# A change to a kernel

A Trainium2 kernel in raw Bass. Each change is traced through the code before it is run; then its result is given, and at the end why.

## The inputs

The reference program's inputs, by name, type and shape:

~~~text
x: float32 [8, 512, 1024]
cond_2048: float32 [8, 1024]
L0_cond_Wq: float32 [16, 512, 32]
L0_cond_Wk: float32 [16, 512, 32]
L0_cond_Wv: float32 [16, 512, 32]
L0_cond_Wo: float32 [512, 512]
L1_cond_coupling: float32 [1024, 1024]
L1_cond_bias: float32 [1024]
~~~

## The kernel

This version passes the check below. Parts that the changes do not touch are left out, as marked.

~~~python
import concourse.bass as bass
from concourse import mybir
from contextlib import ExitStack
import struct
F32 = mybir.dt.float32
F16 = mybir.dt.float16
I32 = mybir.dt.int32
ALU = mybir.AluOpType
ACT = mybir.ActivationFunctionType
AX = mybir.AxisListType
P = 128
B = 8
T = 512
N = 1024
NC = N // P
KT = T // P
DK = 32
VROW = 2 * DK
COLS = NC * B
BANK = 512
NBANK = 8
HALVES = N // BANK
TILES = BANK // P
MASKED = -1e30
DT, EPS, ALPHA, BETA, CLAMP = 0.01, 0.08, 0.7, 0.8, 20.0
SHIFT = ALPHA / BETA
STAGES = 4
STEPS = T
RISE = DT / 2 * EPS
STEP = [DT / 2, DT / 2, DT, DT / 6]
THIRD = 5592405 / 2 ** 24
G1 = [1 - BETA * RISE, 1.0, 0.0]
G2 = [1 - BETA * RISE * G1[0], -BETA * RISE * G1[1], 1.0]
G3 = [1 - 2 * BETA * RISE * G2[0], -2 * BETA * RISE * G2[1], -2 * BETA * RISE * G2[2]]
P_SUM = [(k == 0) + 2 * G1[k] + 2 * G2[k] + G3[k] for k in range(3)]
Q_SUM = [-DT * RISE * G2[0], 1 - DT * RISE * G2[1], 2 - DT * RISE * G2[2]]
def single(x):
    return struct.unpack("f", struct.pack("f", x))[0]
CURVE = single(-STEP[3] / 3)
OFFSET = single((STEP[3] + THIRD) / CURVE)
Q_STEP = [single(THIRD * Q_SUM[1]), single(Q_SUM[2] / Q_SUM[1])]
Q_KEPT = 1 - THIRD - Q_STEP[0] * Q_STEP[1] - (CURVE * OFFSET - STEP[3] - THIRD)
P_ALL = 1 + P_SUM[2]
CHUNKS = [(0, 3), (3, 8)]
NCH = len(CHUNKS)
ORDER = [(0, 0), (0, 1), (1, 0), (1, 1)]
PARTS = 2
FIRST, REST = range(PARTS)
SQ = 32
STRIPS = P // SQ
ROWS = PARTS * B
PE_STAGES = 2
UNROLLED = 2
TANH_EXP = 12
TANH_SCALE = 2.0 ** TANH_EXP
COUP_EXP = 14
UNIT_EXP = TANH_EXP + COUP_EXP
FORECASTS = [1.0, 1.5, 2.0]
DRIVE_LOADS = 8
MATRICES = 4
FILLED = MATRICES + 8
STORE_STEPS = 32
def build(nc, x, x_pt, cond, cond_p, wq, wk, wv, wo, coupling_t, bias_p, out_pt):
    ctx = ExitStack()
    with ctx:
        def sb(name, shape, dt=F32):
            return ctx.enter_context(nc.sbuf_tensor(name, shape, dt))
        def sem(name):
            return ctx.enter_context(nc.semaphore(name))
# ... lines 70 to 74 left out
        xb = sb("xb", [P, KT, N])
# ... lines 76 to 105 left out
        def state():
            first = next(states)
            return xb_cols[:, first:first + COLS]
# ... lines 109 to 111 left out
        bounds = units[:, 8:12]
        q_st = [state() for s in range(STAGES)]
# ... lines 114 to 117 left out
        cubic = state()
        base = state()
        z = state()
        z2 = state()
        z3 = state()
        z_first_part = state()
# ... lines 124 to 127 left out
        p_st = state()
        p_raw = state()
        bias_b = state()
        drive_b = [state() for k in range(2)]
        drive_p = state()
        g0 = state()
        y = state()
        y_less = state()
        q_share = state()
        rise = state()
        q_sum = [state() for k in range(3)]
        p_sum = [state() for k in range(4)]
        z_rest = state()
        ps = ctx.enter_context(nc.psum_tensor("ps", [P, NBANK, BANK], F32))
        score_ps = [ps[:, 0:2, :].rearrange("p a n -> p (a n)"), ps[:, 2:4, :].rearrange("p a n -> p (a n)")]
# ... lines 143 to 165 left out
        coup_low = sem("coup_low")
        setup = sem("setup")
        qkv_done = sem("qkv_done")
        q_ready = sem("q_ready")
# ... lines 170 to 183 left out
        out_done = sem("out_done")
        out_added = sem("out_added")
        product_done = [sem(f"product_done{j}") for j in range(NCH)]
        product_turned = [sem(f"product_turned{j}") for j in range(NCH)]
        q_next = [sem(f"q_next{j}") for j in range(NCH)]
        tanh_ready = [sem(f"tanh_ready{j}") for j in range(NCH)]
        first_ready = [sem(f"first_ready{j}") for j in range(NCH)]
        rest_ready = [sem(f"rest_ready{j}") for j in range(NCH)]
        start_ready = sem("start_ready")
        start_done = sem("start_done")
        start_turned = sem("start_turned")
        forecast_ready = sem("forecast_ready")
        hat_ready = sem("hat_ready")
        square_ready = sem("square_ready")
        cubic_ready = sem("cubic_ready")
        base_ready = sem("base_ready")
        z_ready = sem("z_ready")
        z_rest_ready = sem("z_rest_ready")
        p_ready = sem("p_ready")
        q_share_ready = sem("q_share_ready")
        clipped = sem("clipped")
        traced = sem("traced")
        drive_p_ready = sem("drive_p_ready")
        def cols(t, blocks):
            return t[:, B * blocks[0]:B * blocks[1]]
        def by_block(t, blocks):
            return cols(t, blocks).rearrange("p (c b) -> p c b", b=B)
        def product(stage, j):
            w = CHUNKS[j][1] - CHUNKS[j][0]
            return ps[:, NCH * (stage % 2) + j, 0:w * SQ]
        def turned_sum(j, part):
            return turned_sums[:, CHUNKS[j][0]:CHUNKS[j][1], B * part:B * (part + 1)]
        def first_sums():
            return turned_sums[:, :, B * FIRST:B * (FIRST + 1)]
        def all_blocks(t):
            return t.rearrange("p (c b) -> p c b", b=B)
        def tanh_part(parity, j, part):
            return tanh_parts[:, parity, CHUNKS[j][0]:CHUNKS[j][1], B * part:B * (part + 1)]
        def coup_stage(c):
            first = T - (NC - c) * N // COLS
            return steps[:, first:first + N // COLS, :].rearrange("p t c -> p (t c)")
        def coup_strip(c, g):
            return coup_stage(c).rearrange("p (c g i) -> p g c i", g=STRIPS, i=SQ)[:, g, :, :]
        def wait_if_any(engine, semaphore, count):
            if not (isinstance(count, int) and count == 0):
                engine.wait_ge(semaphore, count)
        block = ctx.enter_context(nc.Block())
        @block.sync
        def _(sp):
            for i, w in enumerate((wq, wk, wv)):
                sp.dma_start(w_qkv[:, :, DK * i:DK * (i + 1)],
                             w.rearrange("(c p) d -> p c d", p=P)).then_inc(consts_loaded, 16)
            sp.dma_start(cond_sb[:, :, :], cond_p).then_inc(consts_loaded, 16)
            sp.dma_start(bias_sb[:, :], bias_p).then_inc(consts_loaded, 16)
            def load(b):
                wait_if_any(sp, qkv_done, b)
                sp.dma_start(xb[:, :, :], x[bass.ds(b, 1), :, :].rearrange("o (c p) n -> p (o c) n", p=P))\
                  .then_inc(x_loaded, 16)
                wait_if_any(sp, k_ready, b)
                wait_if_any(sp, mask_row_ready, b)
                sp.dma_start(mask_bc[:, :], cond[bass.ds(b, 1), :].broadcast_to([DK + 1, N]))\
                  .then_inc(mask_loaded, 16)
            load(0)
            for c in range(NC):
                sp.dma_start(coup_stage(c), coupling_t[P * c:P * (c + 1), :]).then_inc(coup_loaded[c], 16)
            for i in range(DRIVE_LOADS):
                if i == DRIVE_LOADS - DRIVE_LOADS // 4:
                    sp.wait_ge(coup_high, NC)
                    sp.wait_ge(coup_low, NC)
                s = slice(i * T // DRIVE_LOADS, (i + 1) * T // DRIVE_LOADS)
                sp.dma_start(steps[:, s, :], x_pt[:, s, :]).then_inc(drive_loaded, 16)
            with sp.Fori(1, B) as b:
                load(b)
            with sp.Fori(0, T // STORE_STEPS) as i:
                sp.wait_ge(traced, i * STORE_STEPS + (1 + STORE_STEPS))
                sp.dma_start(out_pt[:, bass.ds(i * STORE_STEPS, STORE_STEPS), :],
                             steps[:, bass.ds(i * STORE_STEPS, STORE_STEPS), :]).then_inc(stored, 16)
            sp.wait_ge(stored, 16 * (T // STORE_STEPS))
        @block.gpsimd
        def _(pool):
            nc.gpsimd.memset(ident[:, :], 0.0).then_inc(pool_ready, 1)
            pool.wait_ge(pool_ready, 1)
            nc.gpsimd.memset(stack[:, :, :], 0.0).then_inc(pool_ready, 1)
            pool.wait_ge(pool_ready, 2)
            nc.gpsimd.affine_select(out=ident[:, :], in_=ident[:, :], compare_op=ALU.not_equal, fill=1.0,
                                    base=0, pattern=[[-1, P]], channel_multiplier=1).then_inc(pool_ready, 1)
            pool.wait_ge(pool_ready, 3)
            nc.gpsimd.affine_select(out=stack[:, :, :], in_=stack[:, :, :], compare_op=ALU.not_equal,
                                    fill=1.0, base=0, pattern=[[-DK, P // DK], [-1, DK]],
                                    channel_multiplier=1).then_inc(pool_ready, 1)
            fills = [(wo_sum[:, :], 0.0), (ones_row[:, :], 1.0), (head_t[:, :], 0.0),
                     (q_aug[:, :], 0.0), (k_aug[:, :], 0.0), (q_aug[DK:DK + 1, :], 1.0),
                     (drive[:, 0, :], 0.0), (drive[:, 1 + T:3 + T, :], 0.0)]
            for i, (buffer, value) in enumerate(fills):
                pool.wait_ge(pool_ready, 4 + i)
                nc.gpsimd.memset(buffer, value).then_inc(pool_ready, 1)
        @block.scalar
        def _(act):
            act.dma_start(probs[:, :, :].rearrange("p a (c n) -> p (a c) n", n=T),
                          wo.rearrange("(c p) n -> p c n", p=P)).then_inc(wo_loaded, 16)
            def copy_turned(b, t):
                act.wait_ge(turned[1], b * NC + (t + 1))
                q0 = P * (t % TILES)
                if t % TILES == 0:
                    wait_if_any(act, head_done, b * HALVES + t // TILES)
                nc.scalar.activation(probs_t[:, 4:8, q0:q0 + P],
                                     turn_ps[1].rearrange("p (k q) -> p k q", q=P), ACT.Copy)\
                  .then_inc(turned_copied[1], 1)
            def copy_q_v(b):
                act.wait_ge(qkv_done, b + 1)
                nc.scalar.activation(q_aug[0:DK, :], qkv_ps[0:DK, :], ACT.Copy).then_inc(q_ready, 1)
                nc.scalar.activation(v_t[:, :], qkv_ps[2 * DK:3 * DK, :], ACT.Copy).then_inc(v_copied, 1)
            def copy_head(b, half):
                act.wait_ge(head_done, b * HALVES + (half + 1))
                wait_if_any(act, out_done, b * NC + TILES * half)
                nc.scalar.activation(head_t[:, :], head_ps, ACT.Copy).then_inc(head_ready, 1)
            def attend(b, more):
                for t in range(NC):
                    act.wait_ge(max_ready, b * NC + (t + 1))
                    if t < 2:
                        wait_if_any(act, turned[1], b * NC)
                    else:
                        act.wait_ge(turned[1], b * NC + (t - 1))
                    nc.scalar.activation(probs[:, t % 2, :], score_ps[t % 2], ACT.Exp,
                                         bias=neg_max[:, t:t + 1],
# ... lines 309 to 316 left out
                copy_head(b, 1)
            act.wait_ge(pool_ready, FILLED)
            copy_q_v(0)
            act.wait_ge(scale_ready, 1)
            for c in range(NC):
                for g in range(STRIPS):
                    last = nc.scalar.activation(coup[:, c, 0, g, :, :], coup_strip(c, g), ACT.Copy,
                                                scale=coup_scale[:, 0:1])
                last.then_inc(coup_high, 1)
            attend(0, True)
            with act.Fori(1, B - 1) as b:
                attend(b, True)
            attend(B - 1, False)
            def tanh(q, j, count):
                act.wait_ge(q_next[j], count)
                nc.scalar.activation(cols(tanh_sb, CHUNKS[j]), cols(q, CHUNKS[j]), ACT.Tanh, scale=unit_of[1.0])\
                  .then_inc(tanh_ready[j], 1)
            def first_part_as_now(parity, j, count):
                act.wait_ge(tanh_ready[j], count)
                nc.scalar.activation(tanh_part(parity, j, FIRST), by_block(tanh_sb, CHUNKS[j]), ACT.Copy,
                                     scale=TANH_SCALE).then_inc(first_ready[j], 1)
            def first_part_from_forecast(parity, factor, forecasts, made):
                act.wait_ge(forecast_ready, forecasts)
                nc.scalar.activation(tanh_hat[:, :], forecast[:, :], ACT.Tanh, scale=unit_of[factor])\
                  .then_inc(hat_ready, 1)
                act.wait_ge(hat_ready, forecasts)
                act.wait_ge(rest_ready[NCH - 1], made)
                for j in range(NCH):
                    nc.scalar.activation(tanh_part(parity, j, FIRST), by_block(tanh_hat, CHUNKS[j]), ACT.Copy,
                                         scale=TANH_SCALE).then_inc(first_ready[j], 1)
            unit_of = {}
            act.wait_ge(unit_ready, 1)
            for i, factor in enumerate(FORECASTS):
                unit_of[factor] = act.alloc_register(f"unit{i}")
                act.load(unit_of[factor], unit[0:1, i:i + 1].bitcast(I32))
            for j in range(NCH):
                tanh(q_st[0], j, 1)
            for j in range(NCH):
                act.wait_ge(tanh_ready[j], 1)
                nc.scalar.activation(tanh_part(1, j, FIRST), by_block(tanh_sb, CHUNKS[j]), ACT.Copy,
                                     scale=TANH_SCALE).then_inc(start_ready, 1)
            for j in range(NCH):
                first_part_as_now(0, j, 1)
            nc.scalar.activation(square[:, :], q_st[0][:, :], ACT.Square, scale=unit_of[1.0]).then_inc(square_ready, 1)
            with act.Fori(1, 1 + STAGES * STEPS, STAGES * UNROLLED) as now:
                for u in range(STAGES * UNROLLED):
                    s = u % STAGES
                    following = (s + 1) % STAGES
                    parity = following % 2
                    made = act.snap(now + 1)
                    q = q_st[following] if following else q_raw
                    for j in range(NCH):
                        tanh(q, j, made)
                        if following % 2 == 1:
                            first_part_as_now(parity, j, made)
                    if following == 0:
                        act.wait_ge(clipped, act.snap(now >> 2))
                    nc.scalar.activation(square[:, :], q_st[following][:, :], ACT.Square, scale=unit_of[1.0]).then_inc(square_ready, 1)
                    if following % 2 == 1:
                        first_part_from_forecast(1 - parity, 2.0 if following == 1 else 1.5, act.snap(made >> 1), made)
                    if s == 0:
                        nc.scalar.activation(q_share[:, :], q_st[0][:, :], ACT.Copy, scale=Q_KEPT)\
                          .then_inc(q_share_ready, STAGES)
                    now = made
        @block.tensor
        def _(pe):
# ... lines 383 to 389 left out
            def scores(b, t):
                if t == 1:
                    wait_if_any(pe, probs_ready, b * NC)
                if t >= 2:
                    pe.wait_ge(probs_ready, b * NC + (t - 1))
                for h in range(HALVES):
                    last = nc.tensor.matmul(score_ps[t % 2][:, BANK * h:BANK * (h + 1)],
                                            q_aug[:, P * t:P * (t + 1)], k_aug[:, BANK * h:BANK * (h + 1)],
                                            start=True, stop=True)
                last.then_inc(scores_done, 1)
# ... lines 400 to 426 left out
            def output(b, t):
                pe.wait_ge(head_ready, b * HALVES + (t // TILES + 1))
                if t % TILES >= 2:
                    pe.wait_ge(out_added, b * NC + (t - 1))
                q0 = P * (t % TILES)
                nc.tensor.matmul(out_ps[t % 2], head_t[:, q0:q0 + P], wo_sum[:, :], start=True, stop=True)\
                  .then_inc(out_done, 1)
            def project(b):
                pe.wait_ge(x_loaded, b * 16 + 16)
                if not isinstance(b, int) or b > 0:
                    pe.wait_ge(probs_ready, b * NC - 1)
                for h in range(HALVES):
                    for c in range(KT):
                        last = nc.tensor.matmul(qkv_ps[0:3 * DK, BANK * h:BANK * (h + 1)], w_qkv[:, c, :],
                                                xb[:, c, BANK * h:BANK * (h + 1)],
                                                start=(c == 0), stop=(c == KT - 1))
                last.then_inc(qkv_done, 1)
# ... lines 444 to 479 left out
            attend(0, True)
            with pe.Fori(1, B - 1) as b:
                attend(b, True)
            attend(B - 1, False)
            def products(s, kj, j, begins, ends):
                n0, n1 = CHUNKS[j]
                for k in range(*CHUNKS[kj]):
                    for part in range(PARTS):
                        for g in range(STRIPS):
                            last = nc.tensor.matmul(
                                product(s, j)[SQ * g:SQ * g + ROWS, :],
                                tanh_parts[:, s % 2, k, :],
                                coup[:, k, part, g, n0:n1, :].rearrange("p c i -> p (c i)"),
                                start=begins and k == CHUNKS[kj][0] and part == 0,
                                stop=ends and k == CHUNKS[kj][1] - 1 and part == PARTS - 1,
                                tile_position=(0, SQ * g), skip_group_check=True)
                return last
            pe.wait_ge(start_ready, NCH + 1)
            for kj, j in ORDER:
                last = products(1, kj, j, kj == 0, kj == NCH - 1)
            last.then_inc(start_done, 1)
            with pe.Fori(1, 1 + STAGES * STEPS, PE_STAGES) as now:
                for s in range(PE_STAGES):
                    seen = [False] * NCH
                    left = [NCH] * NCH
                    for place, (kj, j) in enumerate(ORDER):
                        if not seen[kj]:
                            pe.wait_ge(first_ready[kj], now)
                            pe.wait_ge(rest_ready[kj], now)
                            seen[kj] = True
                        left[j] -= 1
                        last = products(s, kj, j, left[j] == NCH - 1, left[j] == 0)
                        if left[j] == 0:
                            last.then_inc(product_done[j], 1)
                        if place == len(ORDER) // 2:
                            after = pe.snap(now + 1)
                    now = after
        @block.vector
        def _(dve):
            V = nc.vector
            def axpy(out, a, factor, c, op1=ALU.add):
                return V.scalar_tensor_tensor(out=out, in0=a, scalar=factor, in1=c, op0=ALU.mult, op1=op1)
            dve.wait_ge(pool_ready, MATRICES)
            for g in range(STRIPS):
# ... lines 524 to 528 left out
            def row_max(b, t):
                dve.wait_ge(scores_done, b * NC + (t + 1))
                V.tensor_reduce(neg_max[:, t:t + 1], score_ps[t % 2], AX.X, ALU.max, negate=True)\
                 .then_inc(max_ready, 1)
            def copy_turned_low(b, t):
                dve.wait_ge(turned[0], b * NC + (t + 1))
                q0 = P * (t % TILES)
                if t % TILES == 0:
                    wait_if_any(dve, head_done, b * HALVES + t // TILES)
                V.tensor_copy(probs_t[:, 0:4, q0:q0 + P], turn_ps[0].rearrange("p (k q) -> p k q", q=P))\
                 .then_inc(turned_copied[0], 1)
            def scale_rows(b, half):
                r = slice(TILES * half, TILES * (half + 1))
                dve.wait_ge(probs_ready, b * NC + TILES * (half + 1))
                V.reciprocal(inv_sum[:, r], row_sum[:, r]).then_inc(inv_ready, 1)
                dve.wait_ge(inv_ready, b * HALVES + (half + 1))
                V.tensor_tensor(row_scale[:, r].rearrange("p (c o) -> p c o", o=1),
                                inv_sum[:, r].rearrange("p (c o) -> p c o", o=1),
                                cond_sb[:, r, bass.ds(b, 1)], ALU.mult).then_inc(row_scale_ready, 1)
            def add_output(b, t):
                dve.wait_ge(out_done, b * NC + (t + 1))
                dve.wait_ge(row_scale_ready, b * HALVES + (t // TILES + 1))
                column = steps[:, :, bass.ds(b + B * t, 1)].rearrange("p t o -> p (t o)")
                axpy(column, out_ps[t % 2], row_scale[:, t:t + 1], column).then_inc(out_added, 1)
            dve.wait_ge(consts_loaded, 16 * 5)
            dve.wait_ge(pool_ready, FILLED)
            def scale_k(b):
                dve.wait_ge(qkv_done, b + 1)
                dve.wait_ge(mask_loaded, b * 16 + 16)
                axpy(k_aug[0:DK, :], qkv_ps[DK:2 * DK, :], DK ** -0.5, mask_bc[0:DK, :], ALU.mult)\
                    .then_inc(k_ready, 1)
                V.tensor_scalar(k_aug[DK:DK + 1, :], mask_bc[DK:DK + 1, :], -MASKED, MASKED, ALU.mult, ALU.add)\
                 .then_inc(mask_row_ready, 1)
# ... lines 562 to 588 left out
            dve.wait_ge(maxes_ready, 1)
            V.tensor_reduce(all_max[:, :], col_max[:, :], AX.X, ALU.max).then_inc(maxes_ready, 1)
            scale_k(0)
            dve.wait_ge(max_turned, 1)
            V.tensor_reduce(top[:, :], small_ps[0:1, 0:P], AX.X, ALU.max).then_inc(top_ready, 1)
            dve.wait_ge(max_spread, 1)
            V.tensor_scalar(all_max[:, :], small_ps[:, 0:1], 2.0 ** -64, 2.0 ** 100, ALU.max, ALU.min)\
             .then_inc(setup, 1)
            dve.wait_ge(setup, 1)
            V.tensor_scalar(power[:, :].bitcast(I32), all_max[:, :].bitcast(I32), 0x7f800000, None,
                            ALU.bitwise_and).then_inc(setup, 1)
            dve.wait_ge(setup, 2)
            V.reciprocal(inv_power[:, :], power[:, :]).then_inc(setup, 1)
            dve.wait_ge(setup, 3)
            V.tensor_scalar(coup_scale[:, :], inv_power[:, :], 2.0 ** COUP_EXP, None, ALU.mult)\
             .then_inc(scale_ready, 1)
            dve.wait_ge(scale_ready, 1)
            for c in range(NC):
                dve.wait_ge(coup_high, c + 1)
                for g in range(STRIPS):
                    last = V.scalar_tensor_tensor(out=coup[:, c, 1, g, :, :], in0=coup_strip(c, g),
                                                  scalar=coup_scale[:, 0:1], in1=coup[:, c, 0, g, :, :],
                                                  op0=ALU.mult, op1=ALU.subtract)
                last.then_inc(coup_low, 1)
            attend(0, True)
            with dve.Fori(1, B - 1) as b:
                attend(b, True)
            attend(B - 1, False)
            for i, factor in enumerate(FORECASTS):
                last = V.tensor_scalar(unit[:, i:i + 1], power[:, :], factor * 2.0 ** -UNIT_EXP, None, ALU.mult)
            last.then_inc(unit_ready, 1)
            last = V.tensor_scalar(inv_unit[:, :], inv_power[:, :], 2.0 ** UNIT_EXP, None, ALU.mult)
            for i, bound in enumerate([-CLAMP, CLAMP, -CLAMP - SHIFT, CLAMP - SHIFT]):
                last = V.tensor_scalar(bounds[:, i:i + 1], inv_power[:, :], 2.0 ** UNIT_EXP, single(bound),
                                       ALU.mult, ALU.mult)
            last.then_inc(setup, 1)
            V.memset(ps[:, 0:2 * NCH, :].rearrange("p a n -> p (a n)"), 0.0)
            V.memset(tanh_parts[:, 1, :, B * REST:B * (REST + 1)], 0.0).then_inc(start_ready, 1)
            dve.wait_ge(setup, 4)
            V.tensor_scalar(q_st[0][:, :], cond_sb[:, :, :].rearrange("p c b -> p (c b)"), inv_unit[:, 0:1], None,
                            ALU.mult)
            V.tensor_scalar(p_st[:, :], cond_sb[:, :, :].rearrange("p c b -> p (c b)"), -SHIFT, inv_unit[:, 0:1],
                            ALU.add, ALU.mult)
            V.memset(z[:, :], 0.0).then_inc(setup, 1)
            dve.wait_ge(setup, 5)
            for c in range(NC):
                last = V.tensor_scalar(cols(y, (c, c + 1)), cols(z, (c, c + 1)), bias_sb[:, c:c + 1],
                                       -SHIFT, ALU.add, ALU.add)
            last.then_inc(setup, 1)
            dve.wait_ge(setup, 6)
            for j in range(NCH):
                V.engine_nop().then_inc(q_next[j], 1)
            V.tensor_scalar(bias_b[:, :], y[:, :], inv_unit[:, 0:1], None, ALU.mult).then_inc(setup, 1)
            dve.wait_ge(setup, 7)
            axpy(drive_b[1][:, :], steps[:, 1, :], inv_unit[:, 0:1], bias_b[:, :])
            axpy(drive_b[0][:, :], steps[:, 0, :], inv_unit[:, 0:1], bias_b[:, :]).then_inc(setup, 1)
            dve.wait_ge(setup, 8)
            V.tensor_tensor(drive_p[:, :], drive_b[0][:, :], p_st[:, :], ALU.subtract).then_inc(setup, 1)
            def turn_product(s, j, now):
                dve.wait_ge(product_done[j], now)
                V.transpose(turned_sums[:, CHUNKS[j][0]:CHUNKS[j][1], :].rearrange("p c r -> p (c r)"),
                            product(s, j)).then_inc(product_turned[j], 1)
            def q_of(s, j, now):
                if j == 0:
                    dve.wait_ge(base_ready, now)
                dve.wait_ge(product_turned[j], now)
                out = q_st[s + 1] if s + 1 < STAGES else q_raw
                axpy(by_block(out, CHUNKS[j]), turned_sum(j, REST), STEP[s],
                     by_block(base, CHUNKS[j])).then_inc(q_next[j], 1)
            def rest_of(parity, j, made):
                dve.wait_ge(tanh_ready[j], made)
                axpy(tanh_part(parity, j, REST), by_block(tanh_sb, CHUNKS[j]), TANH_SCALE,
                     tanh_part(1 - parity, j, FIRST), ALU.subtract).then_inc(rest_ready[j], 1)
            def cubic_of(stage, made):
                dve.wait_ge(square_ready, made)
                V.scalar_tensor_tensor(out=cubic[:, :], in0=square[:, :], scalar=-3.0 if stage < 3 else OFFSET,
                                       in1=q_st[stage][:, :], op0=ALU.add, op1=ALU.mult)\
                 .then_inc(cubic_ready, 1)
            def base_of(stage, made):
                dve.wait_ge(cubic_ready, made)
                axpy(base[:, :], cubic[:, :], -STEP[stage] / 3 if stage < 3 else CURVE, z_first_part[:, :]).then_inc(base_ready, 1)
            def with_first_part(stage, out, z_of_stage):
                return axpy(all_blocks(out), first_sums(), STEP[stage], all_blocks(z_of_stage))
            def z_of_first(now=None):
                if now is not None:
                    dve.wait_ge(drive_p_ready, now)
                return axpy(z[:, :], drive_p[:, :], DT / 2, q_st[0][:, :])
            def z_of_second():
                axpy(z2[:, :], g0[:, :], -DT / 2 * RISE, z[:, :])
            def y_of():
                axpy(y[:, :], drive_p[:, :], DT, q_st[0][:, :])
            def y_less_g0():
                axpy(y_less[:, :], g0[:, :], -DT * RISE * G1[0], y[:, :])
            def z_of_third():
                axpy(z3[:, :], rise[:, :], -DT * RISE * G1[1], y_less[:, :])
            def rise_of_first():
                V.tensor_tensor(rise[:, :], q_st[1][:, :], q_st[0][:, :], ALU.subtract)
            def q_sum_g0():
                axpy(q_sum[0][:, :], g0[:, :], Q_SUM[0] / (DT / 2), drive_p[:, :])
            def q_sum_r1():
                axpy(q_sum[1][:, :], q_sum[0][:, :], DT / 2 / Q_SUM[1], rise[:, :])
            def q_sum_r2():
                axpy(q_sum[2][:, :], q_st[2][:, :], Q_STEP[1], q_sum[1][:, :])
            def z_without_last(now):
                dve.wait_ge(q_share_ready, now)
                axpy(z_rest[:, :], q_sum[2][:, :], Q_STEP[0], q_share[:, :]).then_inc(z_rest_ready, STAGES)
            def forecast_third(made):
                dve.wait_ge(q_next[NCH - 1], made)
                axpy(forecast[:, :], q_st[0][:, :], -0.5, q_st[1][:, :]).then_inc(forecast_ready, 1)
            def drive_step_of(now_at):
                V.tensor_tensor(drive_step[:, :], drive_b[1 - now_at][:, :], drive_b[now_at][:, :], ALU.subtract)
            def less_q_of():
                axpy(less_q[:, :], drive_step[:, :], DT, q_st[0][:, :], ALU.subtract)
            def forecast_first(made):
                dve.wait_ge(q_next[NCH - 1], made)
                axpy(forecast[:, :], less_q[:, :], 1 / 3, q_st[3][:, :]).then_inc(forecast_ready, 1)
            def g0_of():
                axpy(g0[:, :], p_st[:, :], -BETA, q_st[0][:, :])
            def p_sum_g0():
                axpy(p_sum[0][:, :], g0[:, :], P_SUM[0] / P_ALL, q_st[0][:, :], ALU.subtract)
            def p_sum_r1():
                axpy(p_sum[1][:, :], rise[:, :], P_SUM[1] / P_ALL, p_sum[0][:, :])
            def p_sum_q2():
                axpy(p_sum[2][:, :], q_st[2][:, :], P_SUM[2] / P_ALL, p_sum[1][:, :])
            def p_sum_q3():
                axpy(p_sum[3][:, :], q_st[3][:, :], 1 / P_ALL, p_sum[2][:, :])
            def p_next():
                axpy(p_raw[:, :], p_sum[3][:, :], DT / 6 * EPS * P_ALL, p_st[:, :])
            def clip_p():
                V.tensor_scalar(p_st[:, :], p_raw[:, :], bounds[:, 2:3], bounds[:, 3:4], ALU.max, ALU.min)\
                 .then_inc(p_ready, STAGES)
            def look_ahead(into, at):
                axpy(drive_b[into][:, :], drive_cols[:, bass.ds(at, COLS)], inv_unit[:, 0:1], bias_b[:, :])
            def drive_less_p(now_at, now):
                dve.wait_ge(p_ready, now)
                V.tensor_tensor(drive_p[:, :], drive_b[now_at][:, :], p_st[:, :], ALU.subtract)\
                 .then_inc(drive_p_ready, STAGES)
            def clip_q(made):
                dve.wait_ge(q_next[NCH - 1], made)
                V.tensor_scalar(q_st[0][:, :], q_raw[:, :], bounds[:, 0:1], bounds[:, 1:2], ALU.max, ALU.min)\
                 .then_inc(clipped, 1)
            def trace(at):
                at = drive_cols[:, bass.ds(at, COLS)]
                axpy(at, q_st[0][:, :], unit[:, 0:1], at).then_inc(traced, 1)
            dve.wait_ge(setup, 9)
            z_of_first().then_inc(setup, 1)
            for j in range(NCH):
                dve.wait_ge(start_ready, NCH + 1)
                rest_of(0, j, 1)
            cubic_of(0, 1)
            dve.wait_ge(start_done, 1)
            for j in range(NCH):
                last = V.transpose(turned_sums[:, CHUNKS[j][0]:CHUNKS[j][1], :].rearrange("p c r -> p (c r)"),
                                   product(1, j))
            last.then_inc(start_turned, 1)
            dve.wait_ge(setup, 10)
            dve.wait_ge(start_turned, 1)
            with_first_part(0, z_first_part, z).then_inc(setup, 1)
            dve.wait_ge(setup, 11)
            base_of(0, 1)
            g0_of()
            def stage(s, now_at, now):
                following = (s + 1) % STAGES
                parity = following % 2
                made = after(now)
                turn_product(s, 0, now)
                if s == 0:
                    y_of()
                if s == 1:
                    p_sum_g0()
                if s == 2:
                    q_sum_r2()
                if s == 3:
                    look_ahead(now_at, (now + 2 * STAGES) * (COLS // STAGES))
                q_of(s, 0, now)
                if s == 0:
                    z_of_second()
                if s == 1:
                    z_of_third()
                if s == 2:
                    p_sum_q2()
                if s == 3:
                    p_next()
                turn_product(s, 1, now)
                rest_of(parity, 0, made)
                q_of(s, 1, now)
                if s == 0:
                    q_sum_g0()
                    y_less_g0()
                if s == 1:
                    q_sum_r1()
                    drive_step_of(now_at)
                if s == 2:
                    z_without_last(now)
                    trace((now - 3) * (COLS // STAGES))
                if s == 3:
                    clip_p()
                    clip_q(made)
                    drive_less_p(1 - now_at, now)
                rest_of(parity, 1, made)
                if s == 0:
                    forecast_third(made)
                    with_first_part(1, z_first_part, z2)
                    cubic_of(1, made)
                    rise_of_first()
                    base_of(1, made)
                if s == 1:
                    with_first_part(2, z_first_part, z3)
                    cubic_of(2, made)
                    p_sum_r1()
                    base_of(2, made)
                    less_q_of()
                if s == 2:
                    forecast_first(made)
                    dve.wait_ge(z_rest_ready, now)
                    with_first_part(3, z_first_part, z_rest)
                    cubic_of(3, made)
                    p_sum_q3()
                    base_of(3, made)
                if s == 3:
                    z_of_first(now).then_inc(z_ready, STAGES)
                    g0_of()
                    dve.wait_ge(z_ready, now)
                    with_first_part(0, z_first_part, z)
                    cubic_of(0, made)
                    base_of(0, made)
                return made
            def after(now):
                return now + 1 if isinstance(now, int) else dve.snap(now + 1)
            def steps_until(now):
                return now // STAGES if isinstance(now, int) else dve.snap(now >> 2)
            order = [((u + 1) % STAGES, (u + 1) // STAGES % 2) for u in range(STAGES * UNROLLED)]
            stage(0, 0, 1)
            with dve.Fori(2, 2 + STAGES * (STEPS - UNROLLED), STAGES * UNROLLED) as now:
                for s, now_at in order:
                    now = stage(s, now_at, now)
            now = 2 + STAGES * (STEPS - UNROLLED)
            for s, now_at in order[:-1]:
                now = stage(s, now_at, now)
            trace(STEPS * COLS)
def kernel(x, cond_2048, L0_cond_Wq, L0_cond_Wk, L0_cond_Wv, L0_cond_Wo, L1_cond_coupling, L1_cond_bias):
    import numpy as np
    import concourse.bacc as bacc
    from concourse.bass_utils import run_bass_kernel_spmd
    x, cond, coupling, bias = (np.asarray(a) for a in (x, cond_2048, L1_cond_coupling, L1_cond_bias))
    arrays = {
        "x": x,
        "x_pt": x.reshape(B, T, NC, P).transpose(3, 1, 2, 0).reshape(P, T, COLS),
        "cond": cond,
        "cond_p": cond.reshape(B, NC, P).transpose(2, 1, 0),
        "wq": np.asarray(L0_cond_Wq)[1],
        "wk": np.asarray(L0_cond_Wk)[1],
        "wv": np.asarray(L0_cond_Wv)[1],
        "wo": np.asarray(L0_cond_Wo),
        "coupling_t": coupling.T,
        "bias_p": bias.reshape(NC, P).T,
    }
    arrays = {k: np.ascontiguousarray(a) for k, a in arrays.items()}
    nc = bacc.Bacc("TRN2", target_bir_lowering=False, num_devices=1,
                   dynamic_dma_scratch_size=1024)
    args = [nc.dram_tensor(f"in_{k}", a.shape, mybir.dt.from_np(a.dtype), kind="ExternalInput").ap()
            for k, a in arrays.items()]
    out = nc.dram_tensor("out_pt", (P, T, COLS), F32, kind="ExternalOutput").ap()
    build(nc, *args, out)
    r = run_bass_kernel_spmd(nc, [{f"in_{k}": a for k, a in arrays.items()}], core_ids=[0])
    got = np.asarray(r.results[0]["out_pt"])
    return np.ascontiguousarray(got.reshape(P, T, NC, B).transpose(3, 1, 2, 0).reshape(B, T, N))
~~~

## The check

Each version is built for the chip and then run in the instruction-level simulator with its race detector on. The run must end, and the outputs must be finite and agree with the reference within bounds. A version can fail by a data race, a semaphore race, a deadlock, NaN or inf, wrong values, a read of memory that it has not written, or a refusal by the build. The simulator fills memory that was never written with NaN and refuses most reads of bytes that still belong to an earlier tile. The race detector takes semaphore waits and drains, with what follows from them, as order. Queue order serves between TensorE's matmuls and transposes, except in the row-tile case below; on another engine it does not order a compute instruction's write after an earlier compute instruction's read, whatever the distance. It also counts as data races, when nothing orders them, two engines on one PSUM bank and 32-partition quadrant, reads included; two matmuls from different row tiles of one tiling mode into one bank and quadrant; and two Pool instructions in which different Q7 cores both read or both write the same 16 partitions, the cores being counted from each operand's start partition. A wait on an engine's compute instruction covers its earlier compute instructions. Most reads of SBUF or PSUM bytes last written under another tensor's name are refused, padding included.

## Change 1, to the kernel above

~~~diff
--- before.py
+++ after.py
@@ -187,8 +187,7 @@
         product_turned = [sem(f"product_turned{j}") for j in range(NCH)]
         q_next = [sem(f"q_next{j}") for j in range(NCH)]
         tanh_ready = [sem(f"tanh_ready{j}") for j in range(NCH)]
-        first_ready = [sem(f"first_ready{j}") for j in range(NCH)]
-        rest_ready = [sem(f"rest_ready{j}") for j in range(NCH)]
+        parts_ready = [sem(f"parts_ready{j}") for j in range(NCH)]
         start_ready = sem("start_ready")
         start_done = sem("start_done")
         start_turned = sem("start_turned")
@@ -196,14 +195,9 @@
         hat_ready = sem("hat_ready")
         square_ready = sem("square_ready")
         cubic_ready = sem("cubic_ready")
-        base_ready = sem("base_ready")
-        z_ready = sem("z_ready")
-        z_rest_ready = sem("z_rest_ready")
-        p_ready = sem("p_ready")
         q_share_ready = sem("q_share_ready")
         clipped = sem("clipped")
         traced = sem("traced")
-        drive_p_ready = sem("drive_p_ready")
         def cols(t, blocks):
             return t[:, B * blocks[0]:B * blocks[1]]
         def by_block(t, blocks):
@@ -334,16 +328,16 @@
             def first_part_as_now(parity, j, count):
                 act.wait_ge(tanh_ready[j], count)
                 nc.scalar.activation(tanh_part(parity, j, FIRST), by_block(tanh_sb, CHUNKS[j]), ACT.Copy,
-                                     scale=TANH_SCALE).then_inc(first_ready[j], 1)
+                                     scale=TANH_SCALE).then_inc(parts_ready[j], 1)
             def first_part_from_forecast(parity, factor, forecasts, made):
                 act.wait_ge(forecast_ready, forecasts)
                 nc.scalar.activation(tanh_hat[:, :], forecast[:, :], ACT.Tanh, scale=unit_of[factor])\
                   .then_inc(hat_ready, 1)
                 act.wait_ge(hat_ready, forecasts)
-                act.wait_ge(rest_ready[NCH - 1], made)
+                act.wait_ge(parts_ready[NCH - 1], act.snap(made * PARTS))
                 for j in range(NCH):
                     nc.scalar.activation(tanh_part(parity, j, FIRST), by_block(tanh_hat, CHUNKS[j]), ACT.Copy,
-                                         scale=TANH_SCALE).then_inc(first_ready[j], 1)
+                                         scale=TANH_SCALE).then_inc(parts_ready[j], 1)
             unit_of = {}
             act.wait_ge(unit_ready, 1)
             for i, factor in enumerate(FORECASTS):
@@ -498,22 +492,21 @@
             for kj, j in ORDER:
                 last = products(1, kj, j, kj == 0, kj == NCH - 1)
             last.then_inc(start_done, 1)
-            with pe.Fori(1, 1 + STAGES * STEPS, PE_STAGES) as now:
+            with pe.Fori(PARTS, PARTS * (1 + STAGES * STEPS), PARTS * PE_STAGES) as parts:
                 for s in range(PE_STAGES):
                     seen = [False] * NCH
                     left = [NCH] * NCH
                     for place, (kj, j) in enumerate(ORDER):
                         if not seen[kj]:
-                            pe.wait_ge(first_ready[kj], now)
-                            pe.wait_ge(rest_ready[kj], now)
+                            pe.wait_ge(parts_ready[kj], parts)
                             seen[kj] = True
                         left[j] -= 1
                         last = products(s, kj, j, left[j] == NCH - 1, left[j] == 0)
                         if left[j] == 0:
                             last.then_inc(product_done[j], 1)
                         if place == len(ORDER) // 2:
-                            after = pe.snap(now + 1)
-                    now = after
+                            after = pe.snap(parts + PARTS)
+                    parts = after
         @block.vector
         def _(dve):
             V = nc.vector
@@ -649,8 +642,6 @@
                 V.transpose(turned_sums[:, CHUNKS[j][0]:CHUNKS[j][1], :].rearrange("p c r -> p (c r)"),
                             product(s, j)).then_inc(product_turned[j], 1)
             def q_of(s, j, now):
-                if j == 0:
-                    dve.wait_ge(base_ready, now)
                 dve.wait_ge(product_turned[j], now)
                 out = q_st[s + 1] if s + 1 < STAGES else q_raw
                 axpy(by_block(out, CHUNKS[j]), turned_sum(j, REST), STEP[s],
@@ -658,7 +649,7 @@
             def rest_of(parity, j, made):
                 dve.wait_ge(tanh_ready[j], made)
                 axpy(tanh_part(parity, j, REST), by_block(tanh_sb, CHUNKS[j]), TANH_SCALE,
-                     tanh_part(1 - parity, j, FIRST), ALU.subtract).then_inc(rest_ready[j], 1)
+                     tanh_part(1 - parity, j, FIRST), ALU.subtract).then_inc(parts_ready[j], 1)
             def cubic_of(stage, made):
                 dve.wait_ge(square_ready, made)
                 V.scalar_tensor_tensor(out=cubic[:, :], in0=square[:, :], scalar=-3.0 if stage < 3 else OFFSET,
@@ -666,12 +657,10 @@
                  .then_inc(cubic_ready, 1)
             def base_of(stage, made):
                 dve.wait_ge(cubic_ready, made)
-                axpy(base[:, :], cubic[:, :], -STEP[stage] / 3 if stage < 3 else CURVE, z_first_part[:, :]).then_inc(base_ready, 1)
+                axpy(base[:, :], cubic[:, :], -STEP[stage] / 3 if stage < 3 else CURVE, z_first_part[:, :])
             def with_first_part(stage, out, z_of_stage):
                 return axpy(all_blocks(out), first_sums(), STEP[stage], all_blocks(z_of_stage))
-            def z_of_first(now=None):
-                if now is not None:
-                    dve.wait_ge(drive_p_ready, now)
+            def z_of_first():
                 return axpy(z[:, :], drive_p[:, :], DT / 2, q_st[0][:, :])
             def z_of_second():
                 axpy(z2[:, :], g0[:, :], -DT / 2 * RISE, z[:, :])
@@ -691,7 +680,7 @@
                 axpy(q_sum[2][:, :], q_st[2][:, :], Q_STEP[1], q_sum[1][:, :])
             def z_without_last(now):
                 dve.wait_ge(q_share_ready, now)
-                axpy(z_rest[:, :], q_sum[2][:, :], Q_STEP[0], q_share[:, :]).then_inc(z_rest_ready, STAGES)
+                axpy(z_rest[:, :], q_sum[2][:, :], Q_STEP[0], q_share[:, :])
             def forecast_third(made):
                 dve.wait_ge(q_next[NCH - 1], made)
                 axpy(forecast[:, :], q_st[0][:, :], -0.5, q_st[1][:, :]).then_inc(forecast_ready, 1)
@@ -715,14 +704,11 @@
             def p_next():
                 axpy(p_raw[:, :], p_sum[3][:, :], DT / 6 * EPS * P_ALL, p_st[:, :])
             def clip_p():
-                V.tensor_scalar(p_st[:, :], p_raw[:, :], bounds[:, 2:3], bounds[:, 3:4], ALU.max, ALU.min)\
-                 .then_inc(p_ready, STAGES)
+                V.tensor_scalar(p_st[:, :], p_raw[:, :], bounds[:, 2:3], bounds[:, 3:4], ALU.max, ALU.min)
             def look_ahead(into, at):
                 axpy(drive_b[into][:, :], drive_cols[:, bass.ds(at, COLS)], inv_unit[:, 0:1], bias_b[:, :])
-            def drive_less_p(now_at, now):
-                dve.wait_ge(p_ready, now)
-                V.tensor_tensor(drive_p[:, :], drive_b[now_at][:, :], p_st[:, :], ALU.subtract)\
-                 .then_inc(drive_p_ready, STAGES)
+            def drive_less_p(now_at):
+                V.tensor_tensor(drive_p[:, :], drive_b[now_at][:, :], p_st[:, :], ALU.subtract)
             def clip_q(made):
                 dve.wait_ge(q_next[NCH - 1], made)
                 V.tensor_scalar(q_st[0][:, :], q_raw[:, :], bounds[:, 0:1], bounds[:, 1:2], ALU.max, ALU.min)\
@@ -747,7 +733,7 @@
             dve.wait_ge(setup, 11)
             base_of(0, 1)
             g0_of()
-            def stage(s, now_at, now):
+            def until_rest(s, now_at, now):
                 following = (s + 1) % STAGES
                 parity = following % 2
                 made = after(now)
@@ -759,7 +745,7 @@
                 if s == 2:
                     q_sum_r2()
                 if s == 3:
-                    look_ahead(now_at, (now + 2 * STAGES) * (COLS // STAGES))
+                    p_next()
                 q_of(s, 0, now)
                 if s == 0:
                     z_of_second()
@@ -768,7 +754,7 @@
                 if s == 2:
                     p_sum_q2()
                 if s == 3:
-                    p_next()
+                    clip_p()
                 turn_product(s, 1, now)
                 rest_of(parity, 0, made)
                 q_of(s, 1, now)
@@ -782,10 +768,11 @@
                     z_without_last(now)
                     trace((now - 3) * (COLS // STAGES))
                 if s == 3:
-                    clip_p()
+                    drive_less_p(1 - now_at)
                     clip_q(made)
-                    drive_less_p(1 - now_at, now)
                 rest_of(parity, 1, made)
+                return made
+            def after_rest(s, now_at, made):
                 if s == 0:
                     forecast_third(made)
                     with_first_part(1, z_first_part, z2)
@@ -800,30 +787,33 @@
                     less_q_of()
                 if s == 2:
                     forecast_first(made)
-                    dve.wait_ge(z_rest_ready, now)
                     with_first_part(3, z_first_part, z_rest)
                     cubic_of(3, made)
                     p_sum_q3()
                     base_of(3, made)
                 if s == 3:
-                    z_of_first(now).then_inc(z_ready, STAGES)
+                    cubic_of(0, made)
+                    z_of_first()
                     g0_of()
-                    dve.wait_ge(z_ready, now)
                     with_first_part(0, z_first_part, z)
-                    cubic_of(0, made)
+                    look_ahead(now_at, (made - 1 + 2 * STAGES) * (COLS // STAGES))
                     base_of(0, made)
-                return made
             def after(now):
                 return now + 1 if isinstance(now, int) else dve.snap(now + 1)
-            def steps_until(now):
-                return now // STAGES if isinstance(now, int) else dve.snap(now >> 2)
-            order = [((u + 1) % STAGES, (u + 1) // STAGES % 2) for u in range(STAGES * UNROLLED)]
-            stage(0, 0, 1)
+            def stage(s, now_at, now):
+                made = until_rest(s, now_at, now)
+                after_rest(s, now_at, made)
+                return made
+            between = [((u + 1) % STAGES, (u + 1) // STAGES % 2) for u in range(STAGES * UNROLLED - 1)]
+            made = until_rest(0, 0, 1)
             with dve.Fori(2, 2 + STAGES * (STEPS - UNROLLED), STAGES * UNROLLED) as now:
-                for s, now_at in order:
+                after_rest(0, 0, now)
+                for s, now_at in between:
                     now = stage(s, now_at, now)
+                until_rest(0, 0, now)
             now = 2 + STAGES * (STEPS - UNROLLED)
-            for s, now_at in order[:-1]:
+            after_rest(0, 0, now)
+            for s, now_at in between:
                 now = stage(s, now_at, now)
             trace(STEPS * COLS)
 def kernel(x, cond_2048, L0_cond_Wq, L0_cond_Wk, L0_cond_Wv, L0_cond_Wo, L1_cond_coupling, L1_cond_bias):
~~~

### Trace

1. The diff in order.
 - Semaphores: `first_ready[j]` and `rest_ready[j]` become one `parts_ready[j]`. `base_ready`, `z_ready`, `z_rest_ready`, `p_ready` and `drive_p_ready` go.
 - ScalarE: `first_part_as_now` and `first_part_from_forecast` increment `parts_ready`. The forecast waits for `made * PARTS` on `parts_ready[1]`.
 - TensorE: `Fori(2, 4098, 4)` with one wait per `kj` on `parts`.
 - VectorE helpers: `rest_of` increments `parts_ready`. `q_of`, `base_of`, `z_of_first`, `z_without_last`, `clip_p` and `drive_less_p` lose waits or increments.
 - Stage body at s=3: `p_next` moves before `q_of(3, 0)`, `clip_p` moves right after it, and `drive_less_p` goes before `clip_q`. `cubic_of(0)` goes first after the rest, and `look_ahead` sits before `base_of(0)`.
 - The stage is split into `until_rest` and `after_rest`, and the loop is rotated.

2. TensorE loop counts. The old range(1, 2049, 2) has 1024 trips. The new range(2, 4098, 4) also has 1024. The waits are 2, 4, then 6, 8; the last trip has 4094, 4096. These are twice the old counts 1 to 2048, so the counts agree.

3. Can 2n on `parts_ready[j]` be met by a wrong mix, such as two firsts and a missing rest?
 - n=1: `first_part_as_now(0, j, 1)` gives 1 and `rest_of(0, j, 1)` gives 1. The first for n=2 needs `tanh(…, 2)`, hence `q_next[j]` at 2, hence `product_done[j]` at 1. `left[j]` reaches 0 only at kj=1, so TensorE has by then passed both waits for 2.
 - n=2 and 3: the forecast writes first number 3 after `parts_ready[1]` >= 4. ScalarE itself gave firsts 1 and 2 there, so the missing two must be rests 1 and 2. `rest_of(parity, 0, …)` precedes `rest_of(parity, 1, …)` on VectorE, so index 0 is covered too.
 - n=4: that first needs product 3, so TensorE has passed 6 on both indices.
 - Last: made=2048 waits 4096, with 2048 firsts and 2048 rests.
 The set of increments behind each wait is therefore unique. `start_ready` was already shared by ScalarE (two) and VectorE (one) for a wait of 3. This suspicion closes.

4. Rotated loop. The first call is `until_rest(0, 0, 1)`. The loop has 255 trips from now=2. A trip runs `after_rest(0, 0, 2)`, stages s=1,2,3,0,1,2,3 at now=2..8, and `until_rest(0, 0, 9)`. The next trip starts at 10, which is the `made` of 9. The tail begins at 2042 and runs stages 2042..2048, as before. The `look_ahead` index is `made - 1 + 8` = now + 8: at now=4 it is 12*16 = 192, the same as before. No deadlock or index fault appears.

5. `base_ready` removed. `base_of` issues before the next stage's `turn_product(s, 0, now)`. `q_of` still waits for `product_turned[0]` at `now`, which that transpose increments, and a wait on an instruction covers its earlier ones. `base` is ordered; this closes.

6. `drive_p_ready` and `p_ready` at the end of s=3. `cubic_of(0, made)` waits for `square_ready` at `made`. ScalarE's `square` waited for `clipped`, incremented by `clip_q`, which now follows `drive_less_p` and `clip_p`. So `z_of_first` reading `drive_p` and `q_st[0]`, and `g0_of` reading `p_st`, are ordered. `drive_less_p` itself reads `p_st` after `q_of(3, 1)`, whose wait for `product_turned[1]` covers the transpose that follows `clip_p`. This closes.

7. `z_rest_ready` removed. At s=2, `z_without_last` writes `z_rest` after `q_of(2, 1)`. Then come `trace`, `rest_of` (waits `tanh_ready[1]`), and `forecast_first` (waits `q_next[1]`). Both waits trace back to `q_of(2, 1)`, which is earlier than the `z_rest` write. `with_first_part(3, z_first_part, z_rest)` then reads it. What wait covers the write? `traced` is waited on only by sync, and `rest_of`'s increment is not awaited by VectorE before that read. No wait does. Three instructions lie between, so only distance separates write and read. The Trainium skill's VectorE page measures that one intervening VectorE op removes a stale read, but also says the DRAIN does not make a same-engine read-after-write safe; the check takes waits and drains as order.

8. The moved pair at s=3, first at now=4:
 - `turn_product(3, 0, 4)` increments `product_turned[0]`.
 - `p_next()` reads `p_sum[3]` and `p_st`, and writes `p_raw`.
 - `q_of(3, 0, 4)` waits `product_turned[0]` >= 4.
 - `clip_p()` reads `p_raw` and writes `p_st`.
 The only wait between `p_next` and `clip_p` is for the transpose, which precedes `p_next`. So is the overwrite of `p_st` ordered after `p_next`'s read of it? `q_next[0]` is incremented after `p_next`, but VectorE waits for nothing derived from it until `rest_of(parity, 0, …)`, which is later than `clip_p`. The write of `p_st` follows an earlier read by queue order alone. The check states that queue order outside TensorE does not give this order, whatever the distance. The read of `p_raw` is uncovered as well. Formerly `clip_p` came after `q_of(3, 1)`, whose `product_turned[1]` wait covered `p_next`.

9. Remaining places.
 - `p_next` now reads `p_sum[3]` after only `product_done[0]`, which reaches back to the previous stage's `rest_of`; `p_sum_q3` came after that. It is uncovered.
 - `z_of_first`, `g0_of`, `with_first_part(0, …)`: `z` is written and read with one op between and no wait.
 - `with_first_part`, `look_ahead`, `base_of(0)`: `cubic_ready` now belongs to a cubic before `z_first_part`'s write, so that read is uncovered too.
 - `look_ahead` overwrites `drive_b[now_at]`, whose readers are in earlier stages or at s=1; those are covered.

10. Weighing. Values would probably come out right, since VectorE issues in order and at least one op sits between each dependent pair. Semaphore counts are sound and no cycle exists. What fails is ordering. In issue order the uncovered read of `z_rest` (s=2, now=3) is first, if distance is not accepted for reads after writes. The overwrite of `p_st` by `clip_p` after `p_next`'s read (now=4) is unordered on every schedule and falls under a stated rule of the check. The forecast is a data race.

Verdict before the run: it fails with a data race (chance of passing: 10 in 100).

### Result

The version failed with a data race.

~~~text
RaceCondition: Single-core race (core 0)
READ(xb) without proper synchronization with prior op WRITE(xb) which is DVE instruction #373, but this READ is only synchronized with DVE instructions through #372.
Prior Instruction I-2006 : DVE TensorScalarPtr wait:S[q_share_ready]>=R[DVE_tmp_1974] out=[dt.float32@xb_set+2624:[[4096, 128], [1, 64]]] in=[dt.float32@xb_set+2304:[[4096, 128], [1, 64]], 0.3333333134651184, dt.float32@xb_set+2048:[[4096, 128], [1, 64]]] op0=AluOpType.mult reverse0=False op1=AluOpType.add reverse1=False apply_transpose=False is_tensor_scalar_addr=False is_scalar_tensor_tensor=True is_tensor_tensor_scan=False negate_second_output=False 
Current Instruction I-2020 : DVE TensorScalarPtr out=[dt.float32@xb_set+1152:[[4096, 128], [1, 64]]] in=[dt.float32@xb_set:[[4096, 128], [32, 8], [1, 8]], 0.0016666666666666668, dt.float32@xb_set+2624:[[4096, 128], [1, 64]]] op0=AluOpType.mult reverse0=False op1=AluOpType.add reverse1=False apply_transpose=False is_tensor_scalar_addr=False is_scalar_tensor_tensor=True is_tensor_tensor_scan=False negate_second_output=False 
~~~

## Trying a fix

Step 7 found this: I-2006 is `z_without_last` (#373), writing `z_rest` at 2624, and I-2020 is `with_first_part(3, …)`, covered only through #372, `q_of(2, 1)`. Steps 8 and 9 name the same slip at `p_raw`, `p_st`, `p_sum[3]`, `z` and `z_first_part`.

~~~diff
--- before.py
+++ after.py
@@ -196,4 +196,5 @@
         square_ready = sem("square_ready")
         cubic_ready = sem("cubic_ready")
+        z_ready = sem("z_ready")
         q_share_ready = sem("q_share_ready")
         clipped = sem("clipped")
@@ -755,7 +756,10 @@
                     p_sum_q2()
                 if s == 3:
+                    dve.wait_ge(q_next[0], made)
                     clip_p()
                 turn_product(s, 1, now)
                 rest_of(parity, 0, made)
+                if s == 2:
+                    z_without_last(now)
                 q_of(s, 1, now)
                 if s == 0:
@@ -766,5 +770,4 @@
                     drive_step_of(now_at)
                 if s == 2:
-                    z_without_last(now)
                     trace((now - 3) * (COLS // STAGES))
                 if s == 3:
@@ -789,13 +792,15 @@
                     forecast_first(made)
                     with_first_part(3, z_first_part, z_rest)
+                    p_sum_q3()
                     cubic_of(3, made)
-                    p_sum_q3()
                     base_of(3, made)
                 if s == 3:
                     cubic_of(0, made)
-                    z_of_first()
+                    z_of_first().then_inc(z_ready, STAGES // 2)
                     g0_of()
-                    with_first_part(0, z_first_part, z)
+                    dve.wait_ge(z_ready, made - 3)
+                    with_first_part(0, z_first_part, z).then_inc(z_ready, STAGES // 2)
                     look_ahead(now_at, (made - 1 + 2 * STAGES) * (COLS // STAGES))
+                    dve.wait_ge(z_ready, made - 1)
                     base_of(0, made)
             def after(now):
~~~

`forecast_first`'s wait on `q_next[1]` now covers `z_rest`; `base_of(3)`'s wait covers `p_sum[3]`; the `q_next[0]` wait covers `p_next`. `z_ready` reaches made - 3, then made - 1, covering `z`, `z_first_part` and the `turned_sums` reads that the next transpose overwrites. `q_sum[2]` is covered by `tanh_ready[0]`, which also lies behind `q_share`. The risks are an overlooked steady-state overlap and the new register expressions; both look small. Chance of passing: 88 in 100.

The patched version passed the check.

The run confirms that the whole patch passes. It was not run on a chip. It cures the fault by completion waits, and no run tested one hunk alone. The removed `z_rest_ready` stays removed. Given up are part of the cut in waits, since `z_ready` returns with two and `clip_p` gains one on `q_next[0]`, and the work of `p_sum_q3` between `cubic_of(3, made)` and `base_of(3, made)`. `p_st` is no read after a write: `clip_p` overwrites what `p_next` reads.

## Why change 1 failed

The deciding rule is the check's: on VectorE, only waits and drains, with what follows from them, order two instructions. Before the change, `dve.wait_ge(z_rest_ready, now)` stood directly before the read and waited on the increment of the instruction that wrote `z_rest`.

On a chip, stale data is unlikely: the Trainium skill's VectorE page measures that one intervening VectorE op removes the stale read. That is not a general guarantee, and this case was not run on a chip.

The trace in hindsight. Step 7 decided it, and the message bears it out: order stops one instruction before the write.

Step 10's "if distance is not accepted" is settled for this read: distance did not serve.

Step 8's fault at `clip_p` and step 9's at `p_sum[3]`, `z` and `z_first_part` were not reached by this run, yet the code supports them. Step 9's "only `product_done[0]`" is too narrow: `base_of(3, made)` waits for `cubic_ready` too, which covers `cubic_of(3, made)`, but `p_sum_q3` comes after that as well, so the read stays uncovered. Step 9 leaves one out: the next `turn_product(0, 0, now)` overwrites `turned_sums` after `with_first_part(0, …)` has read it, and `cubic_ready` no longer covers that read. The patched version orders these places by the wait on `q_next[0]`, by `p_sum_q3` placed before `cubic_of(3, made)`, and by the two waits on `z_ready`.

To carry over. When a change deletes a same-engine semaphore on VectorE or moves an instruction past a wait or past an increment that a wait counts, find for each read the waits before it, trace them back to the newest VectorE instruction that any of them covers, and check that the write stands at or before that one. Do the same for each overwrite and the earlier reads of its bytes.
